# A change to a kernel

A Trainium2 kernel in raw Bass. Each change is traced through the code before it is run; then its result is given, and at the end why.

## The inputs

The reference program's inputs, by name, type and shape:

~~~text
L0_attn_x_bld: float32 [2, 1024, 128]
L0_attn_Wq: float32 [128, 16, 64]
L0_attn_Wkv_down: float32 [128, 32]
L0_attn_Wk_up: float32 [32, 16, 64]
L0_attn_Wv_up: float32 [32, 16, 64]
L0_attn_Wout: float32 [16, 64, 128]
L0_ffn_base_W: float32 [128, 128]
L0_ffn_base_b: float32 [128]
L0_ffn_shared_A: float32 [16, 128]
L0_ffn_shared_B: float32 [128, 16]
L0_ffn_routed_A: float32 [6, 16, 128]
L0_ffn_routed_B: float32 [6, 128, 16]
L0_ffn_router_W: float32 [6, 128]
L0_ffn_router_b: float32 [6]
L0_c: float32 [2, 128]
L0_wmod: float32 [128, 768]
L1_attn_in_proj_w: float32 [384, 128]
L1_attn_in_proj_b: float32 [384]
L1_attn_out_w: float32 [128, 128]
L1_attn_out_b: float32 [128]
L1_ffn_norm_w: float32 [128]
L1_ffn_w_macro: float32 [4, 128]
L1_ffn_w_micro: float32 [4, 2, 128]
L1_ffn_w1: float32 [8, 256, 128]
L1_ffn_w2: float32 [8, 128, 256]
L1_c: float32 [2, 128]
L1_wmod: float32 [128, 768]
~~~

## The kernel

This version passes the check below. Parts that the changes do not touch are left out, as marked.

~~~python
from contextlib import ExitStack
import numpy as np
import concourse.bass as bass
from concourse import mybir
F32 = mybir.dt.float32
F16 = mybir.dt.float16
BF16 = mybir.dt.bfloat16
ALU = mybir.AluOpType
ACT = mybir.ActivationFunctionType
AX = mybir.AxisListType
P = 128
B, L, D = 2, 1024, 128
T = B * L
NT = T // P
CH = 512
NC = T // CH
H0, C0, HD0 = 16, 32, 64
GR = 4
NG = B * H0 // GR
QB = L // P
NH, HD1, WIN, SHIFT = 8, 16, 64, 32
NGR, E1, F1 = 4, 8, 256
UP = 64.0
# ... lines 24 to 26 left out
SEGS = [(0, kb, kb * P) for kb in range(4)] + [(1, kb, max(0, kb - 4) * P) for kb in range(QB)]
SUB = len(SEGS)
# ... lines 29 to 32 left out
BURSTS = [[(3, 0)], [(0, 0), (2, 0)], [(1, 0), (5, 1)], [(4, 0)], [(5, 0)], [(6, 0)], [(7, 0)], [(7, 1)],
          [(4, 1), (6, 1)]]
# ... lines 35 to 44 stand in the diff
TURN_AT.update({SUB * (g - 1) + 6: (g, 0) for g in range(2, NG)})
DRAW = 8
# ... lines 47 to 59 left out
        for i, (k, part) in enumerate(START.get(g, STEADY)):
# ... lines 61 to 72 left out
UNITS = 2 * NC * E1
HALF = 2 * E1
AHEAD = 3
HB, HH = 4, 3
OUT_AT = [UNITS - 14, UNITS - 12, UNITS - 6]
# ... lines 78 to 85 stand in the diff
            return ctx.enter_context(nc.sbuf_tensor(name, shape, dt))
        def sem(name):
            return ctx.enter_context(nc.semaphore(name))
        bank = [ctx.enter_context(nc.psum_tensor(f"bank{i}", [P, CH], F32)) for i in range(2)]
        stT = ctx.enter_context(nc.psum_tensor("stT", [P, 2, 2 * CH], F32))
        bankY = ctx.enter_context(nc.psum_tensor("bankY", [P, CH], F32))
        bankM = ctx.enter_context(nc.psum_tensor("bankM", [P, CH], F32))
# ... lines 93 to 112 left out
        NR = R0 * (E0 + 1)
# ... lines 114 to 119 left out
        earlier = sb("earlier", [P, E0, E0])
# ... lines 121 to 125 left out
        wv_eo = sb("wv_eo", [P, 2, NH // 2, 2 * HD1])
        bq_s = sb("bq_s", [P, 1])
        ga2 = sb("ga2", [P, B])
        ob_v = sb("ob_v", [P, 1])
# ... lines 130 to 136 stand in the diff
        wq_wo = sa("wq_wo", [P, H0, D])
        wk_wv = sa("wk_wv", [P, H0, C0])
# ... lines 139 to 149 left out
        q_hi = [q_hi0[:], xc[:].bitcast(F16).rearrange("p (g t) -> p g t", t=L)]
# ... lines 151 to 172 left out
        wxT = sb("wxT", [NR, T])
        lowr = sb("lowr", [NR, 2, CH])
# ... lines 175 to 193 stand in the diff
            "c_loaded", "gate_loaded", "shift_loaded", "qk_loaded", "w_attn_loaded", "centre_w", "shift_product", "ident_step", "consts", "csil_step", "silu_ready", "mod_product",
            "gate_step", "gates_moved", "x_turned", "xT_ready", "qk_product", "qk_ready", "vo_product", "vo_ready", "lat_product",
            "lat_hi", "lat_top", "lat_ready", "latO_product", "latO_ready", "q_product", "q_hi_ready", "q_lo_ready", "q_staged", "q_lo_later",
# ... lines 197 to 199 left out
        x_loaded = [sem(f"x_loaded{c}") for c in range(NC)]
        max_placed = [sem(f"max_placed{c}") for c in range(2)]
        q_placed = [sem(f"q_placed{i}") for i in range(len(Q_LOTS))]
        N = {n: sem("n_" + n) for n in ("mean", "centred", "squared", "var", "ln", "rstd", "scaled", "h")}
        W = {n: sem("w_" + n) for n in (
# ... lines 205 to 208 left out
            "sub_ready", "exp_ready", "p_turned", "pT_ready", "o_product", "inv_ready",
# ... lines 210 to 220 stand in the diff
                return NC * 3 + FFN_NORMS.index((k, v - 1)) + 1
# ... lines 222 to 225 left out
        def need(eng, s, v):
            if not isinstance(v, int) or v > 0:
                eng.wait_ge(s, v)
        def windows(eng, body):
            def slot(j):
# ... lines 231 to 243 left out
        def need_low(eng, u):
            if u >= 0:
                eng.wait_ge(E["hid_lo_odd" if u % 2 else "hid_lo_even"], u // 2 + 1)
# ... lines 247 to 265 left out
        def _(sp):
# ... lines 267 to 280 left out
            sp.dma_start(wmod[:, 1, :], a["wmod1"]).then_inc(S["gate_loaded"], 16)
            for dst, name in ((bwT, "bwT"), (downT, "downT"), (up, "up"), (rw, "rw"), (bb, "bb"), (wqkv, "wqkv"),
                              (bqkv, "bqkv"), (owT, "owT"), (ob, "ob"), (nw, "nw"), (wrT, "wrT")):
                sp.dma_start(dst[:], a[name]).then_inc(W["small_loaded"], 16)
            sp.dma_start(rb[:], a["rb"].partition_broadcast(P)).then_inc(W["small_loaded"], 16)
            def place_queries(lot):
                g0, g1 = Q_LOTS[lot]
                sp.wait_ge(S["q_hi_ready"], 2 * g1)
                sp.wait_ge(*((S["q_lo_later"], 2 * g1 - 2) if lot else (S["q_lo_ready"], 2)))
                bq, g2, g3 = g0 // GR, g0 % GR, g0 % GR + g1 - g0
                for j in range(GR):
                    for row, src in ((0, q_hi), (C0, q_lo), (2 * C0, q_hi)):
                        sp.dma_start(q_st[row:row + C0, GR * g0 + j:GR * g1:GR, :],
                                     src[bq][C0 * j:C0 * j + C0, g2:g3, :]).then_inc(q_placed[lot], 16)
            def place_max(g, c):
                sp.wait_ge(S["neg_max_ready"], 2 * g + c + 1)
# ... lines 297 to 305 left out
            for g in range(1, NG):
# ... lines 307 to 314 stand in the diff
            sp.wait_ge(S["stored"], 16 * NC)
        @block.gpsimd
        def _(pool):
            pool.memset(identf[:], 0.0).then_inc(S["ident_step"], 1)
            pool.wait_ge(S["ident_step"], 1)
            pool.affine_select(out=identf[:], in_=identf[:], compare_op=ALU.not_equal, fill=1.0, base=0,
                               pattern=[[-1, P]], channel_multiplier=1).then_inc(S["ident_step"], 1)
            pool.memset(centre_w[:], -1.0 / D).then_inc(S["centre_w"], 1)
            pool.wait_ge(S["centre_w"], 1)
            pool.affine_select(out=centre_w[:], in_=centre_w[:], compare_op=ALU.not_equal, fill=1.0 - 1.0 / D, base=0,
                               pattern=[[-1, P]], channel_multiplier=1).then_inc(S["centre_w"], 1)
# ... lines 326 to 331 left out
            pool.affine_select(out=identb[:], in_=identb[:], compare_op=ALU.not_equal, fill=1.0, base=0,
                               pattern=[[-1, P]], channel_multiplier=1).then_inc(S["consts"], 1)
            pool.affine_select(out=maskb[:], in_=maskb[:], compare_op=ALU.is_ge, fill=NEG, base=0,
                               pattern=[[-1, P]], channel_multiplier=1).then_inc(S["consts"], 1)
# ... lines 336 to 338 left out
            pool.memset(ones32[:], 1.0).then_inc(S["consts"], 1)
# ... lines 340 to 362 stand in the diff
            wv = wqkv[:, 2 * D:3 * D].rearrange("p (n e k) -> p n e k", e=2, k=HD1)
            for e in range(2):
                pool.tensor_copy(wv_eo[:, e, :, e * HD1:(e + 1) * HD1], wv[:, :, e, :]).then_inc(W["pchain"], 1)
            def later_low(g, c):
                n, cs = 2 * g + c, slice(c * CH, (c + 1) * CH)
                pool.wait_ge(S["q_staged"], n - 1)
                pool.tensor_tensor(q_lo[g // GR][:, g % GR, cs], q_stage[n % 2], q_hi[g // GR][:, g % GR, cs],
                                   ALU.subtract).then_inc(S["q_lo_later"], 1)
# ... lines 371 to 376 left out
            def mask(t):
                for hs in (slice(0, 2), slice(2, 4)):
# ... lines 379 to 381 left out
                    pool.affine_select(out=tri, in_=tri, compare_op=ALU.is_ge, fill=0.0, base=0,
                                       pattern=[[0, 2], [1, P]], channel_multiplier=-1)\
# ... lines 384 to 396 left out
            for t in range(STEPS + 2):
# ... lines 398 to 405 left out
                if 0 <= pp < STEPS // 2:
                    add_pair(pp, slice(2 - 2 * (t % 2), 4 - 2 * (t % 2)))
# ... lines 408 to 414 stand in the diff
                if stage(2):
                    i, q = stage(2)
                    need(pool, W["v_product"], i - 1)
# ... lines 418 to 430 left out
            for u in range(1, UNITS, 2):
                pool.wait_ge(E["hid_hi"], u + 1)
                pool.tensor_tensor(hidh[:, u % HH, 1, :], hid[:, u % HB, :], hidh[:, u % HH, 0, :], ALU.subtract)\
                    .then_inc(E["hid_lo_odd"], 1)
        @block.tensor
        def _(pe):
            mm = pe.matmul
# ... lines 438 to 455 left out
            def modulations(lo, hi):
                for n in range(lo, hi):
                    m = mm(bankM[:, n * B:(n + 1) * B], wmod[:, n // 6, n % 6 * D:(n % 6 + 1) * D],
                           csil[:, 2, n // 6 * B:n // 6 * B + B], start=True, stop=True)
                return m
# ... lines 461 to 499 left out
            pe.wait_ge(S["qk_ready"], 1)
# ... lines 501 to 507 stand in the diff
                n = 2 * g + c
                b = g // GR
                if n < 2:
                    pe.wait_ge(N["h"], norm_count(0, "h", c + 1))
# ... lines 512 to 519 stand in the diff
                   hT[:, b * L + c * CH:b * L + (c + 1) * CH], start=True, stop=True).then_inc(S["q_product"], 1)
            pe.wait_ge(N["ln"], norm_count(0, "ln", NC))
            queries(0, 0)
            queries(0, 1)
            latents(0)
            latents(1)
            def latent_rows(part):
                if part == 0:
                    pe.wait_ge(N["h"], norm_count(0, "h", NC))
                for i in range(4 * part, 4 * part + 4):
                    m = mm(bankY[:, i * C0:(i + 1) * C0], hT[:, i * P:(i + 1) * P], wkv[:, 0, :], start=True, stop=True)
                if part == 3:
                    m.then_inc(S["latO_product"], 1)
            def value_weights():
                pe.wait_ge(S["w_attn_loaded"], 32)
                pe.wait_ge(S["ln_done"], 1)
                for g in range(H0 // GR):
                    for j in range(GR):
                        h = GR * g + j
                        m = mm(bankM[C0 * j:C0 * j + C0, g * D:(g + 1) * D], wvT[:, h, :], wo[:, h, :],
                               start=True, stop=True)
                m.then_inc(S["vo_product"], 1)
# ... lines 542 to 548 stand in the diff
            def burst(m):
                g = m // NB
                bq = g // GR
                if m % NB == 0:
                    pe.wait_ge(S["q_hi_ready"], 2 * g + 2)
                    need(pe, S["neg_max_ready"], 2 * g)
                if m % NB == FIRST_HALF:
                    pe.wait_ge(S["neg_max_ready"], 2 * g + 1)
                if m == 0:
                    pe.wait_ge(S["lat_hi"], NC // B)
                    pe.wait_ge(S["q_lo_ready"], 2)
                    pe.wait_ge(N["h"], norm_count(0, "h", NC))
                    pe.wait_ge(S["consts"], 7)
                else:
                    pe.wait_ge(S["max_taken"], m)
                parts = list(columns(m))
                diag = [at + width for i, half, at, width in parts if i // 4 == half]
                for i, half, at, width in parts:
                    k0 = bq * L + half * CH
                    for j in range(GR):
                        r = slice(C0 * j, C0 * j + C0)
                        last = mm(quad[j][:, at:at + width], q_hi[bq][r, g % GR, i * P:(i + 1) * P],
                                  lat_hi[r, k0:k0 + width], start=(at == 0), stop=(at + width == CH and not diag))
                for end in diag:
                    for j in range(GR):
                        last = mm(quad[j][:, end - P:end], identb[:], maskb[:], start=False, stop=(end == diag[-1]))
                last.then_inc(S["scores_ready"], 1)
# ... lines 576 to 623 left out
            def sums(pp):
# ... lines 625 to 630 left out
                if pp == 0:
                    pe.wait_ge(S["q_staged"], 2 * NG - 2)
# ... lines 633 to 636 left out
                for j in range(GR):
                    m = mm(bankM[C0 * j:C0 * j + C0, q0:CH], ones32[:], probs_of(2 * pp)[:, j, 0:CH - q0],
                           start=(kb == 0), stop=(kb == 4 * c + 2))
# ... lines 640 to 657 stand in the diff
                first = t % SUB in VALUES_FIRST
# ... lines 659 to 695 left out
            m.then_inc(W["logits"], 1)
# ... lines 697 to 704 left out
            pe.wait_ge(W["weights_ready"], 1)
# ... lines 706 to 709 left out
            for c in range(NC):
                if c >= 2:
                    pe.wait_ge(W["ffn_ready"], c - 1)
                mm(outb[c % 2][:], bwT[:], hT[:, c * CH:(c + 1) * CH], start=True, stop=False)
                pe.wait_ge(W["low_ready"], c + 1)
                mm(outb[c % 2][:], up[:], lowr[:, c % 2, :], start=False, stop=True).then_inc(W["ffn_product"], 1)
# ... lines 716 to 722 stand in the diff
                pe.wait_ge(N["h"], norm_count(2, "h", (3, 3, h2_count, h2_count)[c]))
                need(pe, W["k_biased"], c - 1)
                mm((bankY, bankM)[c % 2][:], wqkv[:, D:2 * D], hT[:, c * CH:(c + 1) * CH], start=True, stop=True)\
# ... lines 726 to 785 left out
            def mean(c):
# ... lines 787 to 789 left out
                mm(quad[c % 2], mean_w[:], xT[:, c * CH:(c + 1) * CH], start=True, stop=True).then_inc(N["mean"], 1)
            def var(k, c):
                pe.wait_ge(N["squared"], norm_count(k, "squared", c + 1))
                if k < 5:
# ... lines 794 to 800 stand in the diff
                    to = bank[1][:]
# ... lines 802 to 808 stand in the diff
                m.then_inc(E["logits"], 1)
# ... lines 810 to 816 stand in the diff
            def turn_out(c):
                pe.wait_ge(x_final, c + 1)
                need(pe, S["out_rows"], c)
# ... lines 820 to 823 left out
            def first_product(u):
                q, e = u // E1, u % E1
# ... lines 826 to 845 stand in the diff
                if e == 0:
                    need(pe, E["z"], q - 1)
# ... lines 848 to 869 left out
            pe.wait_ge(W["w_lo"], 2)
# ... lines 871 to 879 stand in the diff
                    var(5, 2 * h)
                    var(5, 2 * h + 1)
                if s == 4:
# ... lines 883 to 890 stand in the diff
                    turn_out(OUT_AT.index(u))
# ... lines 892 to 894 left out
        def _(act):
            A = nc.scalar.activation
            act.preload_act_table_set("natural_log_exp_and_others")
            act.wait_ge(S["c_loaded"], 32)
            A(csil[:, 0, :], cT[:].rearrange("p l b -> p (l b)"), ACT.Exp, scale=-1.0).then_inc(S["csil_step"], 1)
            def copy_in(c):
                act.wait_ge(S["x_turned"], c + 1)
                A(xT[:, c * CH:(c + 1) * CH], quad[c % 2], ACT.Copy).then_inc(S["xT_ready"], 1)
            def square_in(c):
                act.wait_ge(N["centred"], c + 1)
                A(sq[:, c * CH:(c + 1) * CH], centred[c], ACT.Square).then_inc(N["squared"], 1)
            def inv_root_in(c):
                cs = slice(c * CH, (c + 1) * CH)
                act.wait_ge(N["var"], c + 1)
                A(rstd[:, cs], quad[2 + c % 2], ACT.Ln, bias=epsc[:, 0:1]).then_inc(N["ln"], 1)
                act.wait_ge(N["ln"], c + 1)
                A(rstd[:, cs], rstd[:, cs], ACT.Exp, scale=-0.5).then_inc(N["rstd"], 1)
# ... lines 912 to 926 left out
            def norm(k, eps, centre):
                for i in range(NC + 1):
                    if i < NC:
                        cs = slice(i * CH, (i + 1) * CH)
                        act.wait_ge(N["centred"], norm_count(k, "centred", i + 1))
                        A(sq[:, cs], xc[:, cs], ACT.Square).then_inc(N["squared"], 1)
                    if i >= 1:
                        cs = slice((i - 1) * CH, i * CH)
                        act.wait_ge(N["var"], norm_count(k, "var", i))
                        A(rstd[:, cs], quad[2 + (i - 1) % 2], ACT.Ln, bias=epsc[:, eps:eps + 1]).then_inc(N["ln"], 1)
                        act.wait_ge(N["ln"], norm_count(k, "ln", i))
                        A(rstd[:, cs], rstd[:, cs], ACT.Exp, scale=-0.5).then_inc(N["rstd"], 1)
            def latents(c):
                act.wait_ge(S["lat_product"], c + 1)
                cs = slice(c * CH, (c + 1) * CH)
                A(lat_hi[:, cs], bank[c % 2][:], ACT.Copy).then_inc(S["lat_hi"], 1)
                A(lat[0:2 * C0, cs], bank[c % 2][0:2 * C0, :], ACT.Copy).then_inc(S["lat_top"], 1)
            def queries(g, c):
                n = 2 * g + c
                act.wait_ge(S["q_product"], n + 1)
                A(q_hi[g // GR][:, g % GR, c * CH:(c + 1) * CH], q_bank(n), ACT.Copy).then_inc(S["q_hi_ready"], 1)
                if n >= 2:
                    need(act, S["q_lo_later"], n - 3)
                    A(q_stage[n % 2], q_bank(n), ACT.Copy).then_inc(S["q_staged"], 1)
            queries(0, 0)
# ... lines 952 to 958 stand in the diff
            def exps(t, part):
                width = CH - SEGS[t % SUB][2]
                if part == 0:
# ... lines 962 to 966 left out
                for j in (2 * part, 2 * part + 1):
                    e = 4 * t + j
                    act.wait_ge(S["st_ready"], e + 1)
                    A(probs_of(t)[:, j, 0:width], bank[e % 2][:, 0:width], ACT.Exp).then_inc(S["exp_done"], 1)
            def move_y(g, c):
                act.wait_ge(S["lat_done"], SUB * g + (4 if c == 0 else SUB))
                if g > 0:
                    act.wait_ge(S[("y_n0_ready", "y_n1_ready")[c]], g)
                A(y_raw[:, c, :], bankY[:], ACT.Copy).then_inc(S["y_moved"], 1)
            def log_sum(g, c):
# ... lines 977 to 979 left out
                A(ln_sum[:, c, :], bankM[:], ACT.Ln).then_inc(S["ln_done"], 1)
            def inverse(g, c):
                act.wait_ge(S["ln_done"], 2 * g + c + 1)
                A(ln_sum[:, c, :], ln_sum[:, c, :], ACT.Exp, scale=-1.0).then_inc(S["inv_ready"], 1)
            def negate_max(g, c):
                act.wait_ge(S["max_turned"], 2 * g + c + 1)
                if g > 0:
# ... lines 987 to 993 stand in the diff
                logged = {8: (g, 0), 4: (g - 1, 1)}.get(k)
                if t < STEPS:
                    exps(t, 0)
                for q in QUERIES_AT.get((t, 0), []):
# ... lines 998 to 1008 left out
                for q in QUERIES_AT.get((t, 1), []):
                    queries(*q)
            norm(1, 0, True)
            act.wait_ge(W["exp_in"], 1)
# ... lines 1013 to 1019 stand in the diff
            outb = (bankM, bank[0])
            for c in range(NC):
# ... lines 1022 to 1024 left out
                A(ffn[:, c % 2, :], outb[c % 2][:], ACT.Identity, bias=bb[:]).then_inc(W["ffn_ready"], 1)
# ... lines 1026 to 1031 left out
            def window(j, stage):
                if stage(2):
# ... lines 1034 to 1036 left out
                    A(pw[:, q], sub[:, q], ACT.Exp).then_inc(W["exp_ready"], 1)
# ... lines 1038 to 1053 left out
            for c in range(NC):
# ... lines 1055 to 1057 left out
                A(ffn[:, c % 2, :], bank[c % 2][:], ACT.Identity, bias=ob_v[:]).then_inc(W["att_ready"], 1)
            def square(k, c):
# ... lines 1060 to 1066 left out
                A(sq[:, cs], (xc if k == 3 else z)[:, cs], ACT.Square).then_inc(N["squared"], 1)
            def inv_root(k, c):
# ... lines 1069 to 1071 left out
                A(rstd[:, cs], bank_v, ACT.Ln, bias=epsc[:, min(k, 4) - 3:min(k, 4) - 2]).then_inc(N["ln"], 1)
                act.wait_ge(N["ln"], norm_count(k, "ln", c + 1))
                A(rstd[:, cs], rstd[:, cs], ACT.Exp, scale=-0.5).then_inc(N["rstd"], 1)
            def xn_high(k, c):
                act.wait_ge(E["xn"], NC * k + c + 1)
                if k:
                    act.wait_ge(E["pre"], E1 * (c + 1))
                A(xnh[:, 0, c * CH:(c + 1) * CH], xc[:, c * CH:(c + 1) * CH], ACT.Copy).then_inc(E["xn_hi"], 1)
# ... lines 1080 to 1088 stand in the diff
                    .then_inc(S["out_rows"], 1)
            square(3, 0)
# ... lines 1091 to 1103 left out
            exp_logits(0, 0)
            square(4, 2)
# ... lines 1106 to 1118 stand in the diff
                A(hidh[:, u % HH, 0, :], hid[:, u % HB, :], ACT.Copy).then_inc(E["hid_hi"], 1)
            for u in range(UNITS + 2):
                k, h, s = next_half(u - AHEAD) if u < UNITS else (0, 0, -1)
# ... lines 1122 to 1129 left out
                    xn_high(k, 2 * h)
                    xn_high(k, 2 * h + 1)
# ... lines 1132 to 1138 stand in the diff
                    hidden_high(u - 2)
                if u < UNITS:
                    silu(u)
            rows_out(NC - 1)
        def add_ffn(dve, V, c):
            dve.wait_ge(W["ffn_ready"], c + 1)
            cs = slice(c * CH, (c + 1) * CH)
            V.scalar_tensor_tensor(out=xT[:, cs], in0=ffn[:, c % 2, :], scalar=mod[:, 0, 5, c // 2:c // 2 + 1],
                                   in1=xT[:, cs], op0=ALU.mult, op1=ALU.add).then_inc(W["x_ffn"], 1)
# ... lines 1148 to 1153 left out
        def _(dve):
# ... lines 1155 to 1215 left out
            def queries(g, c):
                n = 2 * g + c
                dve.wait_ge(S["q_hi_ready"], n + 1)
                cs = slice(c * CH, (c + 1) * CH)
                V.tensor_tensor(q_lo[g // GR][:, g % GR, cs], q_bank(n), q_hi[g // GR][:, g % GR, cs],
                                ALU.subtract).then_inc(S["q_lo_ready"], 1)
# ... lines 1222 to 1232 left out
            def take(m):
                g = m // NB
                dve.wait_ge(S["scores_ready"], m + 1)
                if g > 0 and m % NB == 0:
                    dve.wait_ge(S["max_turned"], 2 * g - 1)
                parts = list(columns(m))
                if len(parts) == 2 and parts[0][3] == parts[1][3]:
                    (b0, i0), (b1, i1) = (max_slot(i, half) for i, half, at, width in parts)
                    assert i0 == i1
                    last = V.tensor_reduce(part_max[:, b0:b1 + 1:b1 - b0, :, i0].rearrange("p b j -> p j b"),
                                           heads_max.rearrange("p j (u t) -> p j u t", u=2), AX.X, ALU.max)
                else:
                    for i, half, at, width in parts:
                        b, i4 = max_slot(i, half)
                        last = V.tensor_reduce(part_max[:, b, :, i4:i4 + 1], heads_max[:, :, at:at + width],
                                               AX.X, ALU.max)
                last.then_inc(S["max_taken"], 1)
                if m % NB == NB - 1:
                    dve.wait_ge(S["max_taken"], m + 1)
                    if g > 0:
                        dve.wait_ge(S["max_turned"], 2 * g)
                    V.tensor_tensor(row_max[:].rearrange("p (j i) -> p j i", j=GR), part_max[:, 1], part_max[:, 2],
                                    ALU.max).then_inc(S["row_max_ready"], 1)
# ... lines 1256 to 1262 left out
            def normalise(g):
# ... lines 1264 to 1266 left out
                V.tensor_tensor(y_n[:, g % 3, 0, :], y_raw[:, 0, :], ln_sum[:, 0, :], ALU.mult)\
                    .then_inc(S["y_n0_ready"], 1)
            for m in range(FIRST_HALF):
# ... lines 1270 to 1282 stand in the diff
                for part in range(2):
                    if (t, part) in BURST_AT:
                        take(BURST_AT[t, part])
                if t % SUB == 1 and t > SUB:
# ... lines 1287 to 1326 left out
            dve.wait_ge(W["logits"], 1)
            l0 = lg[:, :, 0:E0]
            then(V.tensor_tensor(l0, bank[0][:, 0:NT * E0].rearrange("p (t e) -> p t e", e=E0),
                                 rb[:].unsqueeze(1).broadcast_to([P, NT, E0]), ALU.add))
# ... lines 1331 to 1337 stand in the diff
            V.tensor_copy(wx[:, :, R0:NR].rearrange("p t (e r) -> p t e r", r=R0),
                          wts[:, :, 0:E0].unsqueeze(3).broadcast_to([P, NT, E0, R0])).then_inc(W["weights_ready"], 1)
            lowb = (bank[1], bankY)
# ... lines 1341 to 1350 left out
            then(V.tensor_scalar(bq_s[:], bqkv[:, 0:1], HD1 ** -0.5, None, ALU.mult))
            V.tensor_scalar(ga2[:], mod[:, 1, 2, :], 2.0, None, ALU.mult).then_inc(W["prep"], 1)
            norm(2, 1, 0, 1, shifted=True)
            dve.wait_ge(W["bias_product"], 1)
# ... lines 1355 to 1361 stand in the diff
                    i, q = stage(5)
                    dve.wait_ge(W["o_product"], i + 1)
                    o = (bankY, bankM)[q]
# ... lines 1365 to 1368 left out
                if stage(1):
# ... lines 1370 to 1375 left out
                    V.tensor_tensor(sub[:, q], s4, mx[:, q, :].unsqueeze(2).broadcast_to([P, NH, WIN]),
                                    ALU.subtract).then_inc(W["sub_ready"], 1)
# ... lines 1378 to 1385 left out
            def centre_chunk(c):
                cs = slice(c * CH, (c + 1) * CH)
                dve.wait_ge(N["mean"], norm_count(3, "mean", c + 1))
                V.tensor_tensor(xc[:, cs], xT[:, cs], quad[c % 2], ALU.subtract).then_inc(N["centred"], 1)
            def modulate(c):
                cs, b = slice(c * CH, (c + 1) * CH), c // 2
                dve.wait_ge(N["rstd"], norm_count(3, "rstd", c + 1))
                V.scalar_tensor_tensor(out=xc[:, cs], in0=xc[:, cs], scalar=mod[:, 1, 4, b:b + 1],
                                       in1=rstd[:, cs], op0=ALU.mult, op1=ALU.mult).then_inc(N["scaled"], 1)
                dve.wait_ge(N["scaled"], norm_count(3, "scaled", c + 1))
                V.tensor_scalar(z[:, cs], xc[:, cs], mod[:, 1, 3, b:b + 1], None, ALU.add).then_inc(N["h"], 1)
            def rms(k, c):
                cs = slice(c * CH, (c + 1) * CH)
                dve.wait_ge(N["rstd"], norm_count(4 + k, "rstd", c + 1))
                V.scalar_tensor_tensor(out=xc[:, cs], in0=z[:, cs], scalar=nw[:], in1=rstd[:, cs],
                                       op0=ALU.mult, op1=ALU.mult).then_inc(E["xn"], 1)
            def xn_low(k, c):
# ... lines 1403 to 1415 stand in the diff
                    i.then_inc(W["dchain"], 1)
# ... lines 1417 to 1427 left out
            def route(k, h, step):
                if step == 0:
                    dve.wait_ge(E["logits"], 2 * k + h + 1)
# ... lines 1431 to 1435 left out
                    V.tensor_tensor(lu, lu, stu.unsqueeze(3).broadcast_to([P, HT, NGR, 2]), ALU.subtract)\
                        .then_inc(E["exp_in"], 1)
                if step == 1:
                    dve.wait_ge(E["exp_out"], 2 * k + h + 1)
# ... lines 1440 to 1469 left out
            def final(c):
                cs = slice(c * CH, (c + 1) * CH)
                dve.wait_ge(E["z"], NC + c + 1)
                V.scalar_tensor_tensor(out=xT[:, cs], in0=z[:, cs], scalar=mod[:, 1, 5, c // 2:c // 2 + 1],
                                       in1=xT[:, cs], op0=ALU.mult, op1=ALU.add).then_inc(x_final, 1)
# ... lines 1475 to 1493 left out
            route(0, 0, 3)
# ... lines 1495 to 1507 stand in the diff
                V.tensor_tensor(hidh[:, u % HH, 1, :], hid[:, u % HB, :], hidh[:, u % HH, 0, :], ALU.subtract)\
                    .then_inc(E["hid_lo_even"], 1)
            weigh_hidden(0)
            weigh_hidden(1)
            for u in range(UNITS):
# ... lines 1513 to 1519 left out
                if s == 7:
                    xn_low(k, 2 * h)
# ... lines 1522 to 1529 stand in the diff
                    hidden_low(u)
                if u + 2 < UNITS:
# ... lines 1532 to 1565 left out
~~~

## The check

Each version is built for the chip and then run in the instruction-level simulator with its race detector on. The run must end, and the outputs must be finite and agree with the reference within bounds. A version can fail by a data race, a semaphore race, a deadlock, NaN or inf, wrong values, a read of memory that it has not written, or a refusal by the build. The simulator fills memory that was never written with NaN and refuses most reads of bytes that still belong to an earlier tile. The race detector takes semaphore waits and drains, with what follows from them, as order. Queue order serves between TensorE's matmuls and transposes, except in the row-tile case below; on another engine it does not order a compute instruction's write after an earlier compute instruction's read, whatever the distance. It also counts as data races, when nothing orders them, two engines on one PSUM bank and 32-partition quadrant, reads included; two matmuls from different row tiles of one tiling mode into one bank and quadrant; and two Pool instructions in which different Q7 cores both read or both write the same 16 partitions, the cores being counted from each operand's start partition. A wait on an engine's compute instruction covers its earlier compute instructions. Most reads of SBUF or PSUM bytes last written under another tensor's name are refused, padding included.

## Change 1, to the kernel above

~~~diff
--- before.py
+++ after.py
@@ -35,10 +35,10 @@
 FIRST_HALF = 3
 NB = len(BURSTS)
 assert sorted(u for b in BURSTS for u in b) == [(i, h) for i in range(QB) for h in range(1 + (i >= 4))]
-PRE = FIRST_HALF + 1
+PRE = FIRST_HALF + 2
 STEADY = ((2, 1), (4, 1), (5, 1), (6, 1), (7, 1), (8, 1), (9, 1), (10, 1), (12, 1))
-START = {0: ((0, 0), (0, 1), (1, 1), (2, 0), (2, 1)),
-         1: ((4, 1), (5, 1), (6, 1), (7, 1), (8, 1), (9, 1), (10, 1), (11, 1), (12, 1))}
+START = {0: ((0, 1), (1, 1), (2, 1), (3, 0)),
+         1: ((3, 1), (4, 1), (5, 1), (7, 1), (8, 1), (9, 1), (10, 1), (11, 1), (12, 1))}
 STEPS = SUB * NG
 TURN_AT = {3: (0, 1), 7: (1, 0)}
 TURN_AT.update({SUB * g + 1: (g, 1) for g in range(1, NG)})
@@ -78,8 +78,8 @@
 ROUTE_AT = [5, 6, 8, 9, 10]
 LAST_STAGE = 5
 LATER_Q = [(n // 2, n % 2) for n in range(2, 2 * NG)]
-QUERIES_AT = {(0, 1): [(GR, 0 + 1)], (1, 0): [(GR + 1, 0)], (1, 1): [(GR + 1, 1)], (2, 0): [(GR + 2, 0)],
-              (2, 1): [(GR + 2, 1)], (3, 0): [(GR + 3, 0)], (3, 1): [(GR + 3, 1)]}
+QUERIES_AT = {(0, 0): [(GR, 1)], (0, 1): [(GR + 1, 0)], (1, 1): [(GR + 1, 1)], (2, 1): [(GR + 2, 0)],
+              (3, 0): [(GR + 2, 1)], (3, 1): [(GR + 3, 0), (GR + 3, 1)]}
 def program(nc, a, out):
     with ExitStack() as ctx:
         def sb(name, shape, dt=F32):
@@ -130,7 +130,6 @@
         ones_eo = sb("ones_eo", [P, 2 * HD1])
         nw = sb("nw", [P, 1])
         wrT = sb("wrT", [P, NGR + E1])
-        spread = sb("spread", [104, E1, P], F16)
         attn = ExitStack()
         def sa(name, shape, dt=F32):
             return attn.enter_context(nc.sbuf_tensor(name, shape, dt))
@@ -175,19 +174,21 @@
         ffn = sb("ffn", [P, 2, CH])
         hwin = sb("hwin", [P, 2, P])
         qw = sb("qw", [P, 2, P])
-        kx = sb("kx", [P, 2, 2, NH, WIN])
+        cb1 = sb("cb1", [P, E1, CH])
+        kx = cb1[:, 0:4, :].rearrange("p (q w) (h k) -> p q w h k", q=2, h=NH)
         vw = sb("vw", [P, 2, 2, P])
         mx = sb("mx", [P, 2, NH])
-        sub = sb("sub", [P, 2, NH, WIN])
-        pw = sb("pw", [P, 2, NH, WIN])
+        sub = cb1[:, 4:6, :].rearrange("p q (h k) -> p q h k", h=NH)
+        pw = cb1[:, 6:8, :].rearrange("p q (h k) -> p q h k", h=NH)
         pT = sb("pT", [P, 2, NH // 2 * P])
         inv_w = sb("inv_w", [P, 2, P])
-        w1 = sb("w1", [P, E1 * F1])
-        w2 = sb("w2", [P, E1 * F1])
+        w12 = sb("w12", [P, 2, E1 * F1])
+        w1, w2 = w12[:, 0, :], w12[:, 1, :]
         w1h = sb("w1h", [P, 2, E1 * F1], F16)
         w2h = sb("w2h", [P, 2, E1 * F1], F16)
         xnh = sb("xnh", [P, 2, T], F16)
-        cT16 = sb("cT16", [104, T], F16)
+        cT32 = wxT[0:E1, :]
+        cbw = [w12[:].rearrange("p n (a t) -> p (n a) t", t=CH), cb1[:]]
         hid = sb("hid", [P, HB, 2 * CH])
         hidh = sb("hidh", [P, HH, 2, 2 * CH], F16)
         S = {n: sem(n) for n in (
@@ -210,11 +211,13 @@
             "o_ready", "att_product", "att_ready", "x_att",
             "w_hi", "w_lo", "dchain", "pchain")}
         E = {n: sem("e_" + n) for n in (
-            "xn", "xn_hi", "xn_lo", "logits", "exp_in", "exp_out", "weights_ready", "cw_turned", "c_hi", "c_lo", "pre", "act",
-            "hid_w", "hid_hi", "hid_lo_even", "hid_lo_odd", "y", "cb", "z")}
+            "xn", "xn_hi", "xn_lo", "logits", "exp_in", "exp_out", "weights_ready", "cw_turned", "cw_moved", "cw_stored",
+            "pre", "act", "hid_w", "hid_hi", "hid_lo_even", "hid_lo_odd", "y", "z")}
+        cw_spread = [[sem(f"e_cw_spread{slot}_{e}") for e in range(E1)] for slot in range(2)]
         x_final = sem("x_final")
         x_dram = a["x"].rearrange("b (n p) d -> p (b n) d", p=P)
         out_dram = out.rearrange("b (n p) d -> p (b n) d", p=P)
+        cw_dram = nc.dram_tensor("cw_rows", (2 * NC, E1, CH), F32).ap()
         block = ctx.enter_context(nc.Block())
         def norm_count(k, name, v):
             if k >= 3 and name in ("squared", "var", "ln", "rstd"):
@@ -307,8 +310,18 @@
                 place_max(g, 0)
                 place_max(g, 1)
             sp.wait_ge(S["x_updated"], NG)
-            sp.dma_start(w1[:], a["w1"]).then_inc(W["w12_loaded"], 16)
-            sp.dma_start(w2[:], a["w2"]).then_inc(W["w12_loaded"], 16)
+            sp.dma_start(w1, a["w1"]).then_inc(W["w12_loaded"], 16)
+            sp.dma_start(w2, a["w2"]).then_inc(W["w12_loaded"], 16)
+            for q in range(2 * NC):
+                c = q % NC
+                sp.wait_ge(E["cw_moved"], q + 1)
+                sp.dma_start(cw_dram[q], cT32[:, c * CH:(c + 1) * CH]).then_inc(E["cw_stored"], 16)
+                sp.wait_ge(E["cw_stored"], 16 * (q + 1))
+                if q >= 2:
+                    sp.wait_ge(E["hid_w"], E1 * (q - 1))
+                for e in range(E1):
+                    sp.dma_start(cbw[q % 2][:, e, :], cw_dram[q, e].partition_broadcast(P))\
+                        .then_inc(cw_spread[q % 2][e], 16)
             for c in range(NC):
                 sp.wait_ge(S["out_rows"], c + 1)
                 sp.dma_start(out_dram[:, 4 * c:4 * c + 4, :], x_rows[:, 4 * c:4 * c + 4, :]).then_inc(S["stored"], 16)
@@ -340,23 +353,18 @@
             pool.memset(part_max[:], -3e38).then_inc(S["consts"], 1)
             pool.memset(earlier[:], 1.0).then_inc(W["pchain"], 1)
             pool.memset(head_of[:], 1.0).then_inc(W["pchain"], 1)
-            pool.memset(spread[:], 0.0).then_inc(W["pchain"], 1)
             pool.memset(wv_eo[:], 0.0).then_inc(W["pchain"], 1)
             pool.memset(ones_eo[:], 1.0).then_inc(W["pchain"], 1)
-            pool.wait_ge(W["pchain"], 5)
+            pool.wait_ge(W["pchain"], 4)
             pool.affine_select(out=earlier[:], in_=earlier[:], compare_op=ALU.is_ge, fill=0.0, base=-1,
                                pattern=[[1, E0], [-1, E0]], channel_multiplier=0).then_inc(W["pchain"], 1)
             pool.affine_select(out=head_of[:], in_=head_of[:], compare_op=ALU.is_ge, fill=0.0, base=0,
                                pattern=[[-HD1, NH]], channel_multiplier=1).then_inc(W["pchain"], 1)
-            pool.affine_select(out=spread[:], in_=spread[:], compare_op=ALU.not_equal, fill=1.0, base=0,
-                               pattern=[[-1, E1], [0, P]], channel_multiplier=1).then_inc(W["pchain"], 1)
             pool.affine_select(out=ones_eo[:], in_=ones_eo[:], compare_op=ALU.is_ge, fill=0.0, base=0,
                                pattern=[[-WIN, 2], [0, HD1]], channel_multiplier=1).then_inc(W["pchain"], 1)
-            pool.wait_ge(W["pchain"], 9)
+            pool.wait_ge(W["pchain"], 7)
             pool.affine_select(out=head_of[:], in_=head_of[:], compare_op=ALU.is_ge, fill=0.0, base=HD1 - 1,
                                pattern=[[HD1, NH]], channel_multiplier=-1).then_inc(W["pchain"], 1)
-            pool.affine_select(out=spread[:], in_=spread[:], compare_op=ALU.not_equal, fill=1.0, base=-96,
-                               pattern=[[-1, E1], [0, P]], channel_multiplier=1).then_inc(W["pchain"], 1)
             pool.affine_select(out=ones_eo[:], in_=ones_eo[:], compare_op=ALU.is_ge, fill=0.0, base=WIN - 1,
                                pattern=[[WIN, 2], [0, HD1]], channel_multiplier=-1).then_inc(W["pchain"], 1)
             pool.wait_ge(W["small_loaded"], 16 * 12)
@@ -408,7 +416,6 @@
             normalise(NG - 1)
             pool.wait_ge(S["x_updated"], NG)
             pool.memset(wx[:, :, 0:R0], 1.0).then_inc(W["consts_b"], 1)
-            pool.memset(cT16[0:96, :], 0.0).then_inc(W["consts_b"], 1)
             pool.wait_ge(N["h"], norm_count(2, "h", h2_count))
             pool.wait_ge(W["k_biased"], NC)
             def window(j, stage):
@@ -501,7 +508,7 @@
             def latents(c):
                 pe.wait_ge(N["h"], norm_count(0, "h", c + 1))
                 if c >= 2:
-                    pe.wait_ge(S["q_staged"], 2 * GR - 5 + c)
+                    pe.wait_ge(S["q_staged"], 1 + c)
                 mm(bank[c % 2][:], wkv[:].rearrange("p r c -> p (r c)"), hT[:, c * CH:(c + 1) * CH],
                    start=True, stop=True).then_inc(S["lat_product"], 1)
             def queries(g, c):
@@ -512,8 +519,11 @@
                 if n == 2:
                     pe.wait_ge(S["lat_ready"], NC // B)
                     pe.wait_ge(S["lat_top"], NC // B)
-                if 4 <= n < 2 * GR:
+                if 4 <= n < 6:
                     pe.wait_ge(S["q_staged"], n - 3)
+                if 6 <= n < 2 * GR:
+                    pe.wait_ge(S["lat_ready"], n - 3)
+                    pe.wait_ge(S["lat_top"], n - 3)
                 if n > 2 * GR:
                     pe.wait_ge(S["q_staged"], n - 2)
                 mm(q_bank(n), qk[:, (g % GR) * P:(g % GR + 1) * P],
@@ -542,7 +552,11 @@
             def gate_products():
                 pe.wait_ge(S["gate_loaded"], 32)
                 pe.wait_ge(S["ln_done"], 3)
-                modulations(2, 12).then_inc(S["mod_product"], 1)
+                for lo, hi in ((2, 7), (7, 12)):
+                    for i in range(2):
+                        mm(bankM[:, P:CH], q_hi[0][:, 0, 0:P], q_hi[0][:, 0, P:CH], start=True, stop=True)
+                    m = modulations(lo, hi)
+                m.then_inc(S["mod_product"], 1)
             def keep_clock(n):
                 for i in range(n):
                     mm(bank[1][:], q_hi[0][:, 0, 0:P], q_hi[0][:, 0, 0:CH], start=True, stop=True)
@@ -640,18 +654,21 @@
                 m.then_inc(S["ones_done"], 1)
             for m in range(FIRST_HALF):
                 burst(m)
-                queries(m + 1, 0)
-                queries(m + 1, 1)
-                latent_rows(m)
-            latent_rows(FIRST_HALF)
+                if m < 2:
+                    queries(m + 1, 0)
+                    queries(m + 1, 1)
+                    for part in range(m, 2 * m + 1):
+                        latent_rows(part)
             latents(2)
             latents(3)
+            latent_rows(3)
             turn_max(0, 0)
+            burst(FIRST_HALF)
+            queries(3, 0)
+            queries(3, 1)
             queries(GR, 0)
-            burst(FIRST_HALF)
-            pe.wait_ge(S["lat_ready"], NC)
-            pe.wait_ge(S["lat_top"], NC)
-            keep_clock(8)
+            burst(FIRST_HALF + 1)
+            pe.wait_ge(S["q_staged"], 2 * GR - 2)
             for t in range(STEPS + SUM_LAG):
                 turned, drawn = TURN_AT.get(t), project_of(t)
                 pp = (t - SUM_LAG) // 2 if t % 2 and t >= SUM_LAG else None
@@ -716,7 +733,7 @@
                 if c + 2 < NC:
                     low(c + 2)
             norm(2, lambda e, c: e.wait_ge(W["x_ffn"], c + 1), True)
-            pe.wait_ge(W["pchain"], 14)
+            pe.wait_ge(W["pchain"], 11)
             mm(bank[0][:, 2 * P:2 * P + 1], owT[:], bqkv[:, 2:3], start=True, stop=True)\
                 .then_inc(W["bias_product"], 1)
             for c in range(NC):
@@ -794,7 +811,7 @@
                     pe.wait_ge(N["ln"], norm_count(k, "ln", c + 1) - 2)
                     to = quad[2 + c % 2]
                 elif c % 2 == 0:
-                    pe.wait_ge(E["c_lo"], NC + c)
+                    pe.wait_ge(E["cw_moved"], NC + c)
                     to = bankM[:]
                 else:
                     pe.wait_ge(E["z"], c + 1)
@@ -802,7 +819,7 @@
                 mm(to, mean_w[:], sq[:, c * CH:(c + 1) * CH], start=True, stop=True).then_inc(N["var"], 1)
             def logits(k, h):
                 pe.wait_ge(E["xn"], NC * k + 2 * h + 2)
-                need(pe, E["c_lo"], NC * k + 2 * h)
+                need(pe, E["cw_moved"], NC * k + 2 * h)
                 for i in range(NT // 2):
                     at = (NT // 2 * h + i) * P
                     m = mm(bankM[:, i * 12:(i + 1) * 12], xc[:, at:at + P], wrT[:], start=True, stop=True)
@@ -810,7 +827,7 @@
             def turn_weights(k, c):
                 pe.wait_ge(E["weights_ready"], 2 * k + c // 2 + 1)
                 if c % 2:
-                    pe.wait_ge(E["c_lo"], NC * k + c)
+                    pe.wait_ge(E["cw_moved"], NC * k + c)
                 for i in range(4):
                     m = pe.transpose(bankM[0:E1, i * P:(i + 1) * P], wts[:, 4 * (c % 2) + i, :], identf[:])
                 m.then_inc(E["cw_turned"], 1)
@@ -826,20 +843,13 @@
                 cs = slice(q % NC * CH, (q % NC + 1) * CH)
                 if e == 0:
                     pe.wait_ge(E["xn_lo"], q + 1)
-                need(pe, E["act"], u - 1)
+                need(pe, E["hid_w"], u - 1)
                 for f in range(2):
                     at = e * F1 + f * P
                     for t, (wp, xp) in enumerate(((0, 0), (0, 1), (1, 0))):
                         m = mm(stT[:, u % 2, f * CH:(f + 1) * CH], w1h[:, wp, at:at + P],
                                xnh[:, xp, cs], start=(t == 0), stop=(t == 2))
                 m.then_inc(E["pre"], 1)
-            def spread_weights(u):
-                q, e = u // E1, u % E1
-                cs = slice(q % NC * CH, (q % NC + 1) * CH)
-                if e == 0:
-                    pe.wait_ge(E["c_lo"], q + 1)
-                need(pe, E["hid_w"], u)
-                mm(bankY[:], spread[:, e, :], cT16[:, cs], start=True, stop=True).then_inc(E["cb"], 1)
             def second_product(u):
                 q, e = u // E1, u % E1
                 need_low(pe, u)
@@ -871,9 +881,7 @@
             pe.wait_ge(N["ln"], norm_count(4, "ln", NC))
             first_product(0)
             first_product(1)
-            spread_weights(0)
             first_product(2)
-            spread_weights(1)
             for u in range(UNITS):
                 k, h, s = next_half(u)
                 if s == 1 and k == 1:
@@ -883,8 +891,6 @@
                     logits(k, h)
                 if u + AHEAD < UNITS:
                     first_product(u + AHEAD)
-                if u + 2 < UNITS:
-                    spread_weights(u + 2)
                 if s in (11, 14):
                     turn_weights(k, 2 * h + s // 14)
                 if u in OUT_AT:
@@ -952,7 +958,7 @@
             queries(0, 1)
             latents(0)
             latents(1)
-            for n in range(2, 2 * GR):
+            for n in range(2, 6):
                 queries(n // 2, n % 2)
             latents(2)
             latents(3)
@@ -987,7 +993,8 @@
                     act.wait_ge(max_placed[c], 16 * GR * g)
                 A(neg_max[:, c, :], quad[2][0:GR * 4, 0:P], ACT.Copy, scale=-1.0).then_inc(S["neg_max_ready"], 1)
             negate_max(0, 0)
-            queries(GR, 0)
+            for n in range(6, 2 * GR + 1):
+                queries(n // 2, n % 2)
             for t in range(STEPS + SUM_LAG):
                 g, k = t // SUB, t % SUB
                 moved = {5: (g, 0), 1: (g - 1, 1)}.get(k)
@@ -1013,7 +1020,7 @@
             A(pr[:, :, 0:E0], lg[:, :, 0:E0], ACT.Exp).then_inc(W["exp_out"], 1)
             act.wait_ge(W["w12_loaded"], 32)
             for dst, src in ((w1h, w1), (w2h, w2)):
-                A(dst[:, 0, :], src[:], ACT.Copy, scale=UP).then_inc(W["w_hi"], 1)
+                A(dst[:, 0, :], src, ACT.Copy, scale=UP).then_inc(W["w_hi"], 1)
             for c in range(NC):
                 act.wait_ge(W["wx_turned"], c + 1)
                 A(wxT[:, c * CH:(c + 1) * CH], quad[c][0:NR, :], ACT.Copy).then_inc(W["wxT_ready"], 1)
@@ -1080,9 +1087,11 @@
             def exp_logits(k, h):
                 act.wait_ge(E["exp_in"], 2 * k + h + 1)
                 A(pr[:, 0:NT // 2], lg[:, 0:NT // 2], ACT.Exp).then_inc(E["exp_out"], 1)
-            def weights_high(k, c):
+            def move_weights(k, c):
                 act.wait_ge(E["cw_turned"], NC * k + c + 1)
-                A(cT16[0:E1, c * CH:(c + 1) * CH], bankM[0:E1, :], ACT.Copy).then_inc(E["c_hi"], 1)
+                if k:
+                    act.wait_ge(E["hid_w"], E1 * (c + 1))
+                A(cT32[:, c * CH:(c + 1) * CH], bankM[0:E1, :], ACT.Copy).then_inc(E["cw_moved"], 1)
             def rows_out(c):
                 act.wait_ge(S["out_turned"], c + 1)
                 A(x_rows[:, 4 * c:4 * c + 4, :].rearrange("p n d -> p (n d)"), bankM[:], ACT.Copy)\
@@ -1106,13 +1115,11 @@
             square(4, 3)
             inv_root(4, 2)
             inv_root(4, 3)
-            act.wait_ge(W["consts_b"], 2)
-            weights_high(0, 0)
-            weights_high(0, 1)
+            move_weights(0, 0)
+            move_weights(0, 1)
             def silu(u):
                 act.wait_ge(E["pre"], u + 1)
-                need_low(act, u - HB)
-                A(hid[:, u % HB, :], stT[:, u % 2, :], ACT.Silu, scale=1.0 / UP).then_inc(E["act"], 1)
+                A(stT[:, u % 2, :], stT[:, u % 2, :], ACT.Silu, scale=1.0 / UP).then_inc(E["act"], 1)
             def hidden_high(u):
                 act.wait_ge(E["hid_w"], u + 1)
                 need(act, E["y"], u - HH + 1)
@@ -1132,7 +1139,7 @@
                 if s == 6:
                     exp_logits(k, h)
                 if s in (11, 14):
-                    weights_high(k, 2 * h + s // 14)
+                    move_weights(k, 2 * h + s // 14)
                 if u - AHEAD - 1 in OUT_AT:
                     rows_out(OUT_AT.index(u - AHEAD - 1))
                 if u >= 2:
@@ -1270,13 +1277,15 @@
                 take(m)
             latents(2)
             latents(3)
+            take(FIRST_HALF)
             copy_latents()
-            take(FIRST_HALF)
+            take(FIRST_HALF + 1)
             for t in range(STEPS):
-                if t == DRAW + 1:
+                if t == DRAW:
                     copy_weights()
-                if t == SUB + DRAW + 1:
+                if t == SUB + DRAW:
                     move_gates()
+                if t == SUB + DRAW + 2:
                     gates()
                 if project_of(t) is not None:
                     update(project_of(t))
@@ -1331,7 +1340,7 @@
             softmax_in(l0.unsqueeze(2), 0)
             V.tensor_copy(st[:, 5, :, 0:1], st[:, 0, :, 0:1]).then_inc(W["exp_in"], 1)
             dve.wait_ge(W["exp_out"], 1)
-            dve.wait_ge(W["pchain"], 14)
+            dve.wait_ge(W["pchain"], 11)
             softmax_out(pr[:, :, 0:E0].unsqueeze(2), 1)
             top_two(pr[:, :, 0:E0], wts[:, :, 0:E0], 1e-6)
             dve.wait_ge(W["consts_b"], 1)
@@ -1355,7 +1364,7 @@
             V.tensor_tensor(ob_v[:], bank[0][:, 2 * P:2 * P + 1], ob[:], ALU.add).then_inc(W["prep"], 1)
             for n, (dst, src) in enumerate(((w1h, w1), (w2h, w2))):
                 dve.wait_ge(W["w_hi"], n + 1)
-                V.scalar_tensor_tensor(out=dst[:, 1, :], in0=src[:], scalar=UP, in1=dst[:, 0, :],
+                V.scalar_tensor_tensor(out=dst[:, 1, :], in0=src, scalar=UP, in1=dst[:, 0, :],
                                        op0=ALU.mult, op1=ALU.subtract).then_inc(W["w_lo"], 1)
             def window(j, stage):
                 if stage(5):
@@ -1403,13 +1412,6 @@
                 cs = slice(c * CH, (c + 1) * CH)
                 dve.wait_ge(E["xn_hi"], NC * k + c + 1)
                 V.tensor_tensor(xnh[:, 1, cs], xc[:, cs], xnh[:, 0, cs], ALU.subtract).then_inc(E["xn_lo"], 1)
-            def weights_low(k, c):
-                cs = slice(c * CH, (c + 1) * CH)
-                dve.wait_ge(E["c_hi"], NC * k + c + 1)
-                if k == 0 and c == 0:
-                    dve.wait_ge(W["consts_b"], 2)
-                V.tensor_tensor(cT16[96:104, cs], bankM[0:E1, :], cT16[0:E1, cs], ALU.subtract)\
-                    .then_inc(E["c_lo"], 1)
             def both(*ins):
                 chain2[0] += len(ins)
                 for i in ins:
@@ -1495,13 +1497,13 @@
             rms(0, 2)
             route(0, 0, 4)
             rms(0, 3)
-            weights_low(0, 0)
-            weights_low(0, 1)
             def weigh_hidden(u):
                 dve.wait_ge(E["act"], u + 1)
-                dve.wait_ge(E["cb"], u + 1)
-                h2 = hid[:, u % HB, :].rearrange("p (f t) -> p f t", f=2)
-                V.tensor_tensor(h2, bankY[:].unsqueeze(1).broadcast_to([P, 2, CH]), h2, ALU.mult)\
+                need_low(dve, u - HB)
+                dve.wait_ge(cw_spread[u // E1 % 2][u % E1], 16 * (u // (2 * E1) + 1))
+                halves = "p (f t) -> p f t"
+                V.tensor_tensor(hid[:, u % HB, :].rearrange(halves, f=2), stT[:, u % 2, :].rearrange(halves, f=2),
+                                cbw[u // E1 % 2][:, u % E1, :].unsqueeze(1).broadcast_to([P, 2, CH]), ALU.mult)\
                     .then_inc(E["hid_w"], 1)
             def hidden_low(u):
                 dve.wait_ge(E["hid_hi"], u + 1)
@@ -1522,8 +1524,6 @@
                     xn_low(k, 2 * h + 1)
                 if s in ROUTE_AT:
                     route(k, h, ROUTE_AT.index(s))
-                if s in (12, 15):
-                    weights_low(k, 2 * h + s // 15)
                 if u in OUT_AT:
                     final(OUT_AT.index(u))
                 if u % 2 == 0:
~~~

### Trace

1. The diff, in order.
   - PRE becomes 5. START[0] becomes four slots and START[1] nine shifted slots. QUERIES_AT moves n = 9, 10, 12, 13 and 14.
   - `spread` goes. `kx`, `sub`, `pw` become views of `cb1`, and `w1`, `w2` views of `w12`. `cT16` becomes `cT32 = wxT[0:E1, :]`, and `cbw` is added.
   - Semaphores `c_hi`, `c_lo`, `cb` go. `cw_moved`, `cw_stored`, `cw_spread` and the DRAM tensor `cw_rows` come in.
   - SP gains a store-and-broadcast loop over q = 0..7. Pool loses three `pchain` steps and one `consts_b` step.
   - PE: waits in `latents` and `queries`, filler matmuls in `gate_products`, a reordered prologue, changed `first_product` waits, no `spread_weights`.
   - ACT: queries reordered, `move_weights`, `silu` in place in `stT`.
   - DVE: takes reordered, `copy_weights`, `move_gates`, `gates` moved, `weigh_hidden` reads `stT` and `cbw`.

2. Slot counts. NB = 9 and PRE = 5 leave four bursts of group 0, and START[0] has four entries. START[1] still has nine. SUB = 4 + 8 = 12. The counts close.

3. Prologue banks. PE runs burst 0, n = 2, 3, burst 1, n = 4, 5, burst 2. The row parts are `range(0,1)`, then `range(1,3)`, then 3, so 0..3 are each done once. `latents(2)` waits `q_staged` ≥ 3. The count starts at n = 2, so 3 means n = 4 is staged. `latents(3)` waits for 4, which is n = 5. Then n = 6 waits `lat_ready` and `lat_top` ≥ 3, and n = 7 waits for 4. Every reuse of `bank[n % 2]` waits for its last reader. Before the loop `q_staged` ≥ 6 covers n = 2..7.

4. Does the n = 8 query race? It has no bank wait of its own before or after the change. n = 9 waits `q_staged` ≥ 7, which is n = 8, so n ≥ 8 share one bank. `sums` waits `q_staged` ≥ 14 before it writes `bankM`, which fits that bank being `bankM`. `q_bank` itself is left out.

5. Order against ACT and DVE. ACT: n = 2..5, latents 2 and 3, `negate_max(0, 0)`, n = 6, 7, 8. PE: latents 2 and 3, `turn_max(0, 0)`, burst 3 (waits `neg_max_ready` ≥ 1), n = 6, 7, 8, burst 4. DVE: takes 0..2, latents, take 3, `copy_latents`, take 4. Burst 3 needs `max_taken` ≥ 3 and burst 4 needs 4. No cycle. Groups with bq = 1 need latent chunks 2 and 3. The old explicit waits are gone, but n = 7 waits for the count 4 of both on PE.

6. Steps 0..3. Group 0 ends with burst 8 at (3, 0), and group 1 starts with burst 9 at (3, 1). Burst 9 waits `neg_max_ready` ≥ 2, which needs the turn `TURN_AT[3] = (0, 1)`, and that needs `take(8)`. So PE must place the turn after part 0's burst and before part 1's. Also n = 14 and 15 both sit at (3, 1), and n = 15 waits `q_staged` ≥ 13, which ACT raises after `exps(3, 1)`. PE must therefore issue the scores of (3, 1) before those queries. The deciding lines of the PE step are left out. Staging for n = 15 needs `q_lo_later` ≥ 12, which is n = 13, staged at (3, 0), so that part has room. The place stays open as a deadlock risk.

7. `copy_weights` at t = 8. DVE blocks there until `vo_product`. PE's burst at (8, 1) needs only the take of an earlier t, so PE need not wait on DVE at t = 8. `move_gates` at 20 is like it. `gates` is now at 22, two steps later. Whether an `update` reads its gate before 22 depends on `project_of`, which is left out.

8. Filler matmuls write `bankM[:, 128:512]` with 384 moving columns, f16 on f16, from q_hi[0], which is written. `modulations(2, 12)` writes columns 4..23. The filler's `start=True` clears bits across the bank, but not data (the Trainium skill, PSUM page), and each modulation product is a lone start/stop matmul, so nothing is lost.

9. Pool counts. Memsets 4, then 3 selects give 7, then 2 give 9, then two `wv_eo` copies give 11. Both printed waits became 11. `consts_b` now reaches 1, and DVE waits for 1. The printed waits for 2 are removed.

10. Views and space. `w12` as "p n (a t)" with t = 512 gives a = 4 and 8 rows. `cb1[:, 0:4]` gives [P, 2, 2, 8, 64]. `cb1` takes 16384 bytes where kx, sub and pw took 8192 + 4096 + 4096. `spread` (2048) and `cT16` (4096) are saved.

11. Reuse of `w12` and `cb1`. SP writes them after `cw_moved` ≥ 1 and 2. That comes from ACT after `cw_turned` from PE, which follows `weights_ready` from DVE. Those queues hold the `w_hi` and `w_lo` reads and their own window stages earlier, PE had waited `k_ready` for Pool's `kx` writes, and a wait on an engine's compute instruction covers its earlier compute instructions. `wxT` readers on these queues are covered by the same chain.

12. SP loop. The store of q raises `cw_stored` to 16(q + 1), and SP waits for it before the broadcasts read DRAM. For q = 2 `hid_w` ≥ 8 frees slot 0, and q = 7 waits for 48. u = 0 waits for 16 on [0][0], u = 16 for 32, and u = 63 for 64 on [1][7]. Each semaphore gets its next DMA only after DVE passed the previous wait, so increments do not mix. `move_weights(1, c)` waits `hid_w` ≥ 8(c + 1), and those units needed a broadcast issued after the store of q = c finished, so overwriting `cT32` is safe.

13. Does `stT` race? `first_product(u)` waits `hid_w` ≥ u − 1, so unit u − 2 is weighed, and DVE had waited `act`. ACT and DVE work on different `stT` halves or are ordered by `act`, or by `hid_w` and then `pre`. DVE's product has one PSUM input (`stT`) and one SBUF input (`cbw`), legal by the Trainium skill's PSUM page. `hid[u % 4]` is overwritten after `need_low(dve, u - HB)`, and the low passes waited `hid_hi`.

14. Does the tighter wait deadlock? DVE at loop trip u has weighed up to u + 1. PE can issue `first_product(u + 3)`, which needs `hid_w` ≥ u + 2. ACT trip u + 3 then starts, so a DVE wait on ACT's step with the same s is met. For q = 2, PE turns at u = 11, ACT moves at 14, and DVE needs it for weigh(16) at trip 14. ACT reaches 14 after silu(13), which needs `hid_w` ≥ 12. The first trip: `first_product(2)` needs weigh(0), which needs silu(0) and the q = 0 broadcast, all independent of it. Closed.

15. `bankM` waits on `cw_moved`. DVE no longer reads the turned weights, so ACT's count alone frees the bank. `var(5, 2)` waits for 6, reached by the moves of (1, 0) and (1, 1). SP's out stores follow q = 7, and nothing in the loop waits on `stored`.

16. Weighing. The riskiest new access, the broadcast over `w12`, is closed by `sp.wait_ge(E["cw_moved"], q + 1)` and `sp.wait_ge(E["hid_w"], E1 * (q - 1))`. No fault follows from printed lines. What remains is the order within step 3, where a wrong place of turn or queries would deadlock, and then the late `gates`. The forecast is a pass.

Verdict before the run: it passes the check (chance of passing: 72 in 100).

### Result

The version passed the check. It also gave the right result on a Trainium2 chip.

## Why change 1 passed

A near version failed with a data race:

~~~text
PsumBankConflict: PSUM bank conflict (core 0): PE WRITE(bank0) and the earlier Activation READ(bank0) both use PSUM bank 0, partitions 0-31, and nothing orders them: the earlier instruction is Activation instruction #39 and engine PE is only synchronized with Activation instructions through #37.
Prior Instruction I-5358 : ACT Activation wait:S[q_lo_later]>=3 out=[dt.float32@y_n_set:[[3072, 128], [1, 512]]] in=[dt.float32@bank0_set:[[512, 128], [1, 512]], 0, 1, 0] func=ActivationFunctionType.Copy  update:S[q_staged]++1
[cut]
~~~

From that version to this one:

~~~diff
--- before.py
+++ after.py
@@ -554,7 +554,7 @@
                 pe.wait_ge(S["ln_done"], 3)
                 for lo, hi in ((2, 7), (7, 12)):
-                    m = modulations(lo, hi)
                     for i in range(2):
                         mm(bankM[:, P:CH], q_hi[0][:, 0, 0:P], q_hi[0][:, 0, P:CH], start=True, stop=True)
+                    m = modulations(lo, hi)
                 m.then_inc(S["mod_product"], 1)
             def keep_clock(n):
@@ -669,4 +669,5 @@
             queries(GR, 0)
             burst(FIRST_HALF + 1)
+            pe.wait_ge(S["q_staged"], 2 * GR - 2)
             for t in range(STEPS + SUM_LAG):
                 turned, drawn = TURN_AT.get(t), project_of(t)
~~~

The easiest place to break is where `bank[0]` and `bank[1]` pass from query products to the first scores of the main loop. ACT now runs `negate_max(0, 0)` and then n = 6, 7 and 8. PE's queries n = 6 and 7 wait only for `lat_ready` and `lat_top`, n = 8 has no bank wait, and `burst(FIRST_HALF + 1)` waits for `max_taken`. None of these covers ACT's reads of n = 6.

The near version lacks `pe.wait_ge(S["q_staged"], 2 * GR - 2)`. It also issued the filler matmuls after `modulations(lo, hi)`, but those write `bankM`, not the bank0 that the message names. Its message names ACT's Copy from bank0 into `y_n_set`, with `wait:S[q_lo_later]>=3`. That is `n - 3` at n = 6, so the read is `A(q_stage[n % 2], q_bank(n), ACT.Copy)`, ACT #39. PE is synchronized only through #37, likely `negate_max(0, 0)`, which `burst(FIRST_HALF)` waits for. The PE write is likely the first score of step 0, since `exps` reads `bank[e % 2]`; its issuing line is left out.

`q_staged` counts from n = 2, so n = 6 gives 5 and n = 7 gives 6. The wait for 6 therefore orders both banks' last readers before the loop. The deciding rule is the check's and the message's: two engines on one PSUM bank and quadrant need an order, reads included. The Trainium skill's PSUM page says the same of the chip.

The trace in hindsight. The forecast was right. Step 3 decided it: "Before the loop `q_staged` ≥ 6 covers n = 2..7" is exactly the line the near version lacks, though step 16 ranked the `w12` broadcast as the riskiest access instead. The pass settles the doubts left open in step 6 (the order of turn, scores and queries in step 3) and step 7 (`gates` at t = 22) for the simulated run, and the separate chip run gave the right result. Step 4 rested on the unprinted `q_bank`, step 7 on `project_of`, and step 14 on `next_half`.

To carry over. When query products are moved next to a loop that reuses their PSUM banks, check that the writing engine waits for the last staging read of each bank, by counting which n gives each semaphore value, since waits for earlier readers do not cover it.
